# A change to a kernel

A Trainium2 kernel in raw Bass. Each change is traced through the code before it is run; then its result is given, and at the end why.

## The inputs

From the reference program:

~~~python
kernel_name = 'mk_seq_postln_d1_jaxref_r8_bd0da1'
_drawn_inputs = setup_inputs
def setup_inputs(seed: int=0):
    np.random.seed(seed)
    _w = jnp.asarray
    def _L0_attn_setup():
        import jax, jax.numpy as jnp
        import numpy as np
        B, T, D, H = (4, 256, 128, 16)
        HD = D // H
        EPS = 1e-05
        NEG = 10000000000.0
        key = jax.random.key(seed)
        k1, k2, k3 = jax.random.split(key, 3)
        return {'target': jax.random.normal(k1, (B, T, D), dtype=jnp.float32), 'w_qkv': jax.random.normal(k2, (D, 3 * D), dtype=jnp.float32) * 0.02, 'w_proj': jax.random.normal(k3, (D, D), dtype=jnp.float32) * (0.02 / np.sqrt(24.0)), 'b_proj': jnp.zeros((D,), dtype=jnp.float32), 'ln_gamma': jnp.ones((D,), dtype=jnp.float32), 'ln_beta': jnp.zeros((D,), dtype=jnp.float32)}
    _L0_attn_in = _L0_attn_setup()
    def _L0_ffn_setup():
        import jax, jax.numpy as jnp
        import numpy as np
        B, S, D, E, F = (2, 128, 128, 14, 256)
        key = jax.random.key(seed)
        k0, k1, k2, k3 = jax.random.split(key, 4)
        h = jax.random.normal(k0, (B, S, D), jnp.float32)
        gate_w = jax.random.normal(k1, (E, D), jnp.float32) * 0.02
        w1 = jax.random.normal(k2, (E, D, F), jnp.float32) * (1.0 / np.sqrt(D).astype(np.float32))
        b1 = jnp.zeros((E, F), jnp.float32)
        w2 = jax.random.normal(k3, (E, F, D), jnp.float32) * (1.0 / np.sqrt(F).astype(np.float32))
        b2 = jnp.zeros((E, D), jnp.float32)
        return {'h': h, 'gate_w': gate_w, 'w1': w1, 'b1': b1, 'w2': w2, 'b2': b2}
    _L0_ffn_in = _L0_ffn_setup()
    _d = {'L0_attn_target': _L0_attn_in['target'], 'L0_attn_w_qkv': _L0_attn_in['w_qkv'], 'L0_attn_w_proj': _L0_attn_in['w_proj'], 'L0_attn_b_proj': _L0_attn_in['b_proj'], 'L0_attn_ln_gamma': _L0_attn_in['ln_gamma'], 'L0_attn_ln_beta': _L0_attn_in['ln_beta'], 'L0_ffn_gate_w': _L0_ffn_in['gate_w'], 'L0_ffn_w1': _L0_ffn_in['w1'], 'L0_ffn_b1': _L0_ffn_in['b1'], 'L0_ffn_w2': _L0_ffn_in['w2'], 'L0_ffn_b2': _L0_ffn_in['b2']}
    _x0 = _d['L0_attn_target']
    _d['L0_attn_target'] = jax.random.normal(jax.random.fold_in(jax.random.key(seed), 1), (16, 256, 128), dtype=_x0.dtype)
    del _x0
    return _d
def setup_inputs(seed=0):
    import zlib
    import numpy as np
    out = dict(_drawn_inputs(seed))
    spreads = {'L0_attn_b_proj': (0.0, 0.1),
     'L0_attn_ln_gamma': (1.0, 0.2),
     'L0_attn_ln_beta': (0.0, 0.1),
     'L0_ffn_b1': (0.0, 0.349),
     'L0_ffn_b2': (0.0, 0.1)}
    factors = {'L0_attn_w_qkv': 8.0, 'L0_attn_w_proj': 8.0}
    for name, (base, spread) in spreads.items():
        noise = np.random.default_rng([zlib.crc32(name.encode()), seed]).standard_normal(out[name].shape)
        drawn = base * np.exp(spread * noise) if base else spread * noise
        out[name] = jnp.asarray(drawn.astype(out[name].dtype))
    for name, factor in factors.items():
        out[name] = (out[name] * factor).astype(out[name].dtype)
    return out
~~~

## The kernel

This version passes the check below. Parts that the changes do not touch are left out, as marked.

~~~python
from contextlib import ExitStack
import concourse.bass as bass
from concourse import mybir
F32 = mybir.dt.float32
BF16 = mybir.dt.bfloat16
U32 = mybir.dt.uint32
I32 = mybir.dt.int32
ALU = mybir.AluOpType
ACT = mybir.ActivationFunctionType
X = mybir.AxisListType.X
P = 128
H = 16
EPS = 1e-5
NEG = -1e30
def after(eng, sem, count):
    if not isinstance(count, int) or count > 0:
        eng.wait_ge(sem, count)
def transformer_layer(nc, x, w_qkv, w_proj, b_proj, ln_gamma, ln_beta, gate_w, w1, b1, w2, b2, out):
    B, T, D = x.shape
    E, _, F = w1.shape
    HD = D // H
    SCALE = float(HD) ** -0.5
    TT = T // P
# ... lines 24 to 56 left out
    with ExitStack() as ctx:
        def sb(name, shape, dt=F32):
            return ctx.enter_context(nc.sbuf_tensor(name, shape, dt))
        def ps(name, shape, dt=F32):
            return ctx.enter_context(nc.psum_tensor(name, shape, dt))
        def sem(name):
            return ctx.enter_context(nc.semaphore(name))
        ident = sb("ident", [P, P])
# ... lines 65 to 70 left out
        minus_half = sb("minus_half", [P, 4])
        warm = sb("warm", [P, 1])
# ... lines 73 to 134 left out
        x2_all = sb("x2_all", [P, B, TT * D])
# ... lines 136 to 146 left out
        tiles = sb("tiles", [P, E])
        ones_e = sb("ones_e", [P, E])
        tiles_end = sb("tiles_end", [P, E])
        ended = sb("ended", [P, E])
        skip = sb("skip", [P, E])
        skipped = sb("skipped", [P, E])
        n_ended = sb("n_ended", [P, 1])
        n_skipped = sb("n_skipped", [P, 1])
        tile_f = sb("tile_f", [P, 2])
        expert_part = sb("expert_part", [1, LISTED])
        block_part = sb("block_part", [1, LISTED])
        expert_sum = sb("expert_sum", [1, LISTED // XR])
        block_sum = sb("block_sum", [1, LISTED // 2])
# ... lines 160 to 165 stand in the diff
        esum = sb("esum", [P, NT])
        wgt = sb("wgt", [P, NT, 2])
        assert PIECE <= XR + YR
        tile_rows = sb("tile_rows", [P, XR + YR, ROW])
        rows = tile_rows[:, 0:XR]
        y_rows = tile_rows[:, XR:XR + YR]
        pad = tile_rows[:, 0:PIECE]
        rows_t = sb("rows_t", [P, HR, P])
        expert_now = probs[:, :, :].rearrange("p n q -> p (n q)")[:, 0:XR * SIZE].rearrange("p (s n) -> p s n", s=XR)
        hT = sb("hT", [P, HR, FC, P])
        got = [stack[:, :, :, :].rearrange("p r h q -> p (r h q)").bitcast(F32)[:, 0:NT * D].rearrange(
            "p (i d) -> p i d", d=D) for stack in (q_stack, k_stack)]
        late = probs[:, :, :].rearrange("p n q -> p (n q)")
        OUT = 4
        clipped = late[:, 0:2 * CH * D].rearrange("p (c i d) -> p c i d", c=2, d=D)
# ... lines 181 to 189 stand in the diff
        M_both = ps("M", [P, 1024])
        M = [M_both[:, 512 * i:512 * i + 512] for i in range(2)]
        O = ps("O", [P, 512])
        G = ps("G", [P, 512])
        M1_bf = M[1][:, :].bitcast(BF16)
        acc = [None, O, *(S[i // 2][:, (i % 2) * 512:(i % 2) * 512 + CH * D] for i in range(4)), M[0], G]
        first_acc = (G[:, 0:TT * D], M[1][:, 0:TT * D])
        def prepared(t):
            return (S[t][:, 0:T], S[t][:, 512:512 + 2 * T]) if t < 2 else (G[:, 0:T], G[:, 0:2 * T])
        def projected(t):
            return prepared(t)[1]
        hidden = [S[i // FC][:, (i % FC) * 512:(i % FC) * 512 + P] for i in range(2 * FC)]
        wqk_in = sem("wqk_in")
# ... lines 203 to 208 left out
        warmed = sem("warmed")
# ... lines 210 to 284 left out
        padded = sem("padded")
        rows_in = [sem(f"rows_in{i}") for i in range(XR)]
        sent = [sem(f"sent{i}") for i in range(YR)]
        rows_turned = sem("rows_turned")
        rows_copied = sem("rows_copied")
        expert_ready = sem("expert_ready")
        got_in = [sem(f"got_in{i}") for i in range(NCH)]
        minus_mean_done = sem("minus_mean_done")
        acc_done = sem("acc_done")
        diag_done = sem("diag_done")
        clipped_done = sem("clipped_done")
        x3_done = sem("x3_done")
        x3_last = sem("x3_last")
# ... lines 298 to 304 stand in the diff
        gelu_done = sem("gelu_done")
# ... lines 306 to 311 stand in the diff
        out_sent = [sem(f"out_sent{i}") for i in range(OUT)]
        first_in = sem("first_in")
        fin_last = sem("fin_last")
        def run(eng, body):
            for t in range(B + 6):
                body(t, t % R, t // R)
        def run_tiles(eng, body):
            for s in range(TILES + 5):
# ... lines 320 to 327 stand in the diff
                    if 0 <= c - lag < NCH:
                        stage(c - lag, (half - lag) % 2)
            for c in range(NCH + 4):
                body(c, c % 2)
        M_UNITS = [(1, 0, 2), (1, 2, 2), (0, 0, 4), (1, 4, 2), (1, 6, 2), (0, 4, 4)]
        NM = len(M_UNITS)
        assert NP == 8
        SELECTED = (3, 4, 5, 6)
        def s_unit(t, u):
            return (t - 3, u - 2) if u >= 2 else (t - 4, u + NP - 2)
        def pv_quad(t, u):
            return {2: (t - 4, 2), 3: (t - 4, 3), 5: (t - 3, 0), 7: (t - 3, 1)}.get(u)
        def stack_count(t):
            return 16 * 14 * (t // R + 1)
        def wait_apart(eng, sem, count, *more):
            if not isinstance(count, int):
                count = eng.to_reg(count)
            elif count <= 0:
                return
            eng.wait_ge(weights_in, 80)
            for s in (sem, *more):
                eng.wait_ge(s, count)
# ... lines 350 to 353 left out
        def experts_of(eng, turn):
            return eng.value_load(expert_word[0:1, bass.ds(turn, 1)], min_val=0, max_val=(1 << EXPERT_BITS * XR) - 1)
# ... lines 356 to 359 left out
        def _(sp):
# ... lines 361 to 379 left out
            def body(t, r, lap):
                if t + 1 >= R and on(t + 1):
                    after(sp, xT_ready, t + 2 - R)
                    sp.dma_start(xin[:, (r + 1) % R], x_tiles[t + 1]).then_inc(x_in[(r + 1) % R], 16)
                if on(t - 3):
                    after(sp, residuals, 2 * (t - 3 - R + 1))
                    sp.dma_start(xres[:, (r - 3) % R], x_tiles[t - 3]).then_inc(xres_in[(r - 3) % R], 16)
                if on(t):
                    after(sp, s_ready, NP * (t + 1 - R))
# ... lines 389 to 422 left out
                if t == B + 4:
                    sp.wait_ge(iotas, 6)
                    sp.dma_start(sorted_rows[bass.ds(E * REGION, P)], pad[:, 0]).then_inc(padded, 16)
            run(sp, body)
            sp.wait_ge(words_done, 2)
            def blocks_of(i):
                return sp.value_load(block_word[0:1, bass.ds(i, 1)], min_val=0, max_val=(1 << 2 * BLOCK_BITS) - 1)
            first_blocks = [blocks_of(i) for i in range(XR // 2)]
            blocks = [0]
            def load_rows(s, q, turn):
                if is_tile(s):
# ... lines 434 to 443 left out
                    sp.dma_start(rows[:, q], sorted_rows[bass.ds(n * P, P)]).then_inc(rows_in[q], 16)
            run_tiles(sp, load_rows)
            for q in range(YR):
                sp.wait_ge(sent[q], 16 * len(range(q, TILES, YR)))
            by_chunk = results.rearrange("(k p c i) d -> c k p i d", k=2, p=P, i=CH)
            for c in range(NCH):
                if c >= 2:
                    sp.wait_ge(got_in[c - 2], 32)
                if c == 0:
                    for k in range(2):
                        sp.dma_start(got[k][:, 0:TT], by_chunk[c, k, :, 0:TT]).then_inc(first_in, 16)
                    for k in range(2):
                        sp.dma_start(got[k][:, TT:CH], by_chunk[c, k, :, TT:CH]).then_inc(got_in[c], 16)
                else:
# ... lines 458 to 465 stand in the diff
            for i in range(OUT):
                sp.wait_ge(out_sent[i], 16 * len(range(i, NCH, OUT)))
        @block.gpsimd
        def _(pool):
            pool.memset(ident[:, :], 0.0).then_inc(consts, 1)
            pool.memset(minus_half[:, :], -0.5).then_inc(consts, 1)
            pool.wait_ge(consts, 2)
            pool.affine_select(out=ident[:, :], in_=ident[:, :], compare_op=ALU.not_equal, fill=1.0, base=0,
                               pattern=[[-1, P]], channel_multiplier=1).then_inc(consts, 1)
            pool.wait_ge(consts, 3)
            pool.tensor_copy(ident_bf[:, :], ident[:, :]).then_inc(consts, 1)
            pool.memset(zeroed(k_stack[:, 0]), 0).then_inc(keys_zeroed[0], 1)
# ... lines 478 to 508 left out
            def body(t, r, lap):
                for u in range(NP):
                    if u == 4 and on(t - 5):
                        pool.wait_ge(stats2_done, 2 * TT * (t - 4))
                        pool.tensor_scalar(var_eps2[:, :], moments2[:, :, 1], EPS, None, ALU.add).then_inc(var2_done, 1)
                        pool.tensor_scalar(neg_mean2[:, :], moments2[:, :, 0], -1.0, None, ALU.mult).then_inc(var2_done, 1)
                        pool.wait_ge(var2_done, 2 * (t - 4))
                        pool.tensor_tensor(rstd2[:, :], var_eps2[:, :], minus_half[:, 0:TT], ALU.pow).then_inc(rstd2_done, 1)
                        pool.wait_ge(rstd2_done, t - 4)
                        pool.tensor_tensor(centre2[:, :], neg_mean2[:, :], rstd2[:, :], ALU.mult).then_inc(centred2, 1)
# ... lines 519 to 526 left out
                    if u == 6 and on(t - 4):
                        after(pool, ys_done, t - 4)
                        pool.tensor_tensor(x_beta[:, :, :], xres[:, r], beta_all[:, None, :].broadcast_to([P, TT, D]),
                                           ALU.add).then_inc(residuals, 1)
                    if u == 0 and on(t - 5):
                        pool.wait_ge(stats_done, 2 * TT * (t - 4))
                        after(pool, ys_done, t - 5)
                        pool.tensor_scalar(var_eps[:, :], moments[:, :, 1], EPS, None, ALU.add).then_inc(var_done, 1)
                        pool.wait_ge(var_done, t - 4)
                        pool.tensor_tensor(rstd[:, :], var_eps[:, :], minus_half[:, 0:TT], ALU.pow).then_inc(rstd_done, 1)
                    for n in scatters(t, u) if on(t - 6) else ():
# ... lines 538 to 542 left out
                        pool.indirect_dma_start(sorted_rows, bass.IndirectOffsetOnAxis(
                            ap=row_no[:, q * 2 * TT + n:q * 2 * TT + n + 1], axis=0), x2[:, q, n % 2, n // 2], None).then_inc(scattered[q], 16)
                        if t == B + 5 and n == 0:
                            pool.wait_ge(pad_at_done, 1)
                            pool.wait_ge(iotas, 6)
                            pool.indirect_dma_start(sorted_rows, bass.IndirectOffsetOnAxis(ap=pad_at[0:E * PIECES, 0:1], axis=0),
                                                    pad[0:E * PIECES].rearrange("p j d -> p (j d)"), None).then_inc(pieces_sent, 16)
                    if u == (0 if early(t) else 3) and on(t):
# ... lines 551 to 553 left out
                        pool.tensor_tensor(part_l[:, r], rest[:, :, :], part_m[:, r], ALU.subtract).then_inc(l_split, 1)
# ... lines 555 to 560 left out
                    if u == 5 and on(t - 4):
                        if t == 4:
                            pool.wait_ge(weights_in, 80)
                        pool.wait_ge(xres_in[r], 16 * ((t - 4) // R + 1))
                        after(pool, y_ready, t - 4)
                        pool.tensor_tensor(x_bproj[:, :, :], xres[:, r], bproj_all[:, None, :].broadcast_to([P, TT, D]),
                                           ALU.add).then_inc(residuals, 1)
            run(pool, body)
            def send(s, q, turn):
                if is_tile(s - 5):
                    slot = (s - 5) % YR
                    pool.wait_ge(y_biased, s - 4)
                    pool.indirect_dma_start(results, bass.IndirectOffsetOnAxis(ap=y_rows[:, slot, D:ROW].bitcast(U32), axis=0),
# ... lines 574 to 601 stand in the diff
                    if on(s):
                        act.wait_ge(s_ready, NP * s + n + 1)
                        after(act, pv_done, 4 * s - 4 + n // 2 + 1)
                        act.activation(probs[:, n].rearrange("p (a q) -> p a q", a=2),
                                       S[n % 2][:, :].rearrange("p (a q) -> p a q", a=2)[:, :, 0:T + P], ACT.Exp,
                                       scale=SCALE).then_inc(exp_done, 1)
                    if u == 1 and on(t) and t > 2:
                        act.wait_ge(xT_ready, t + 1)
                        act.copy(xT[:, r], G[:, 0:T]).then_inc(xT_copied, 1)
                    if u == (0 if early(t) else 2) and on(t):
                        act.wait_ge(qk_ready, t + 1)
                        if t >= R:
                            act.wait_ge(stacked[r], stack_count(t - R))
# ... lines 615 to 630 left out
                    if u == 3 and on(t - 4):
                        act.wait_ge(pv_done, 4 * (t - 3))
                        after(act, o_turned, 2 * (t - 4))
# ... lines 634 to 638 left out
                    if u == 5 and on(t - 5):
                        act.wait_ge(centred2, t - 4)
                        after(act, scattered[(r - 5) % R], 16 * 2 * TT * ((t - 5) // R))
                        after(act, x2_kept, t - 5)
                        for i in range(TT):
                            last = act.activation(x2[:, (r - 5) % R, 0, i, 0:D], ys[:, i], ACT.Identity, bias=centre2[:, i:i + 1],
                                                  scale=rstd2[:, i:i + 1])
# ... lines 646 to 652 left out
                    if u == 7 and on(t - 2):
                        act.wait_ge(shift_turned, t - 1)
                        after(act, shifted, 32 * (t - 1 - R))
                        act.copy(shift_t[:, (r - 2) % R], M1_bf[0:2 * H * TT, 0:P]).then_inc(shift_copied, 1)
                        if t == 2:
                            act.wait_ge(shift_copied, t - 1)
                            act.dma_start(q_stack[SHIFT:P:TILE, 0], shift_t[0:2 * NP * TT, 0]).then_inc(shifted, 16)
                    if u == 7 and on(t - 5):
                        act.wait_ge(x2_done, t - 4)
                        act.copy(x2[:, (r - 5) % R, 1, :, 0:D], x2[:, (r - 5) % R, 0, :, 0:D]).then_inc(x2_twice, 1)
                        act.copy(x2_all[:, t - 5].rearrange("p (i d) -> p i d", i=TT), x2[:, (r - 5) % R, 0, :, 0:D]).then_inc(x2_kept, 1)
                    if u == 7 and on(t - 3):
                        act.wait_ge(pv_done, 4 * (t - 3) + 2)
# ... lines 666 to 672 stand in the diff
                if is_tile(s):
                    act.wait_ge(rows_turned, s + 1)
                    after(act, h_ready, FC * (s - HR + 1))
                    act.copy(rows_t[:, s % HR], (G, O)[s % 2][:, 0:P]).then_inc(rows_copied, 1)
                if is_tile(s - 2):
                    after(act, layer2_done, s - 2 - HR + 1)
                    for f in range(FC):
                        act.wait_ge(h_ready, FC * (s - 2) + f + 1)
                        act.activation(hT[:, (s - 2) % HR, f], hidden[s % 2 * FC + f], ACT.Gelu,
# ... lines 682 to 688 stand in the diff
                        act.wait_ge(stacked[i], stack_count(B - R + i))
                if 0 <= n < 2 * NT:
# ... lines 691 to 712 stand in the diff
            dve.memset(ones_bf[:, :], 1.0).then_inc(numbered, 1)
            dve.memset(ones_e[:, :], 1.0).then_inc(numbered, 1)
            dve.memset(seen[0], 0.0).then_inc(seen_done, 1)
            for e in range(E):
                dve.memset(expert_no[:, e:e + 1], float(e)).then_inc(numbered, 1)
            dve.wait_ge(xT_ready, 1)
            dve.tensor_copy(xT[:, 0], prepared(0)[0]).then_inc(xT_copied, 1)
            dve.wait_ge(wqk_in, 16)
            for a in range(2):
                last = dve.tensor_copy(wqk[:, :, D // 2 * a:D // 2 * a + D // 2].rearrange("p w (d g) -> p w d g", d=HD),
                                       wqk_raw[:, 0:2 * D].rearrange("p (w g a d) -> p w a d g", w=2, g=NP, a=2)[:, :, a])
            last.then_inc(consts_v, 1)
            def fold_ident():
# ... lines 726 to 729 left out
            def numbers():
                dve.wait_ge(numbered, 2 + E)
                for a in range(2):
                    dve.tensor_scalar(region_bf[TILE * a:TILE * a + TILE, :], expert_no[TILE * a:TILE * a + TILE, :],
                                      float(REGION // P - 1 + 2 * a), None, ALU.mult).then_inc(numbered, 1)
# ... lines 735 to 746 left out
            def split(t, r):
                dve.wait_ge(h_split, t + 1)
                after(dve, l_split, t)
                dve.tensor_tensor(rest[:, :, :], projected(t).rearrange("p (w q) -> p w q", w=2), part_h[:, r],
                                  ALU.subtract).then_inc(rest_left, 1)
# ... lines 752 to 755 left out
            def place_pieces():
# ... lines 757 to 761 left out
                dve.tensor_scalar(piece_skip[:, :], piece_no[:, :], float(REGION - P), None, ALU.mult).then_inc(pieces_placed, 1)
                dve.wait_ge(pieces_placed, 2)
                dve.wait_ge(numbered, 3 + E + 2 + XR + 2)
                dve.scalar_tensor_tensor(out=piece_first[:, :], in0=tile_no[:, :], scalar=float(PIECE), in1=piece_skip[:, :],
                                         op0=ALU.mult, op1=ALU.add).then_inc(pieces_placed, 1)
            def body(t, r, lap):
# ... lines 768 to 786 left out
                def reduce(i):
                    if not on(t - 2):
                        return
                    half, g0, ng = M_UNITS[i]
                    dve.wait_ge(m_ready, NM * (t - 2) + i + 1)
                    if i == 0:
                        after(dve, shift_made, t - 4)
                    dve.tensor_reduce(row_max[:, (r - 2) % R, :, g0:g0 + ng, half],
# ... lines 795 to 797 left out
                def invert_sums(i):
                    dve.wait_ge(o_turned, 2 * (t - 4) + i + 1)
                    dve.reciprocal(inv_sum[:, i], turned_heads(i)[:, :, HD]).then_inc(inverted, 1)
                def normalise_heads(i):
                    dve.wait_ge(inverted, 2 * (t - 4) + i + 1)
                    after(dve, on_turned, t - 4)
                    dve.tensor_tensor(heads[:, i].rearrange("p (h d) -> p h d", h=H), turned_heads(i)[:, :, 0:HD],
                                      inv_sum[:, i, :, None].broadcast_to([P, H, HD]), ALU.mult).then_inc(o_normed, 1)
# ... lines 806 to 809 left out
                def number_rows():
                    dve.wait_ge(rank_read, t - 5)
                    n = (r - 6) % R
                    with nc.allow_low_precision("whole numbers"):
                        dve.tensor_reduce(row_no[:, n * 2 * TT:(n + 1) * 2 * TT],
                                          row_chosen[:, :, :, :].rearrange("p i k e -> p (i k) e"), X, ALU.add).then_inc(row_ready, 1)
# ... lines 816 to 818 left out
                if on(t - 6):
# ... lines 820 to 823 left out
                    dve.tensor_tensor(both[:, q, 0:TT], chosen[:, :, 0], chosen[:, :, 1], ALU.add).then_inc(both_done, 1)
# ... lines 825 to 827 left out
                if on(t - 5):
                    wait_apart(dve, stats_done, (2 * TT) * (t - 5) + TT)
                    for i in range(TT):
                        dve.bn_aggr(moments[:, i], stats[:, i]).then_inc(stats_done, 1)
                if on(t - 6):
                    dve.wait_ge(rank_ready, t - 5)
                    dve.tensor_tensor(row_chosen[:, :, :, :], chosen[:, :, :, :],
                                      O[:, 0:TT * E].rearrange("p (i e) -> p i e", i=TT)[:, :, None, :].broadcast_to([P, TT, 2, E]),
                                      ALU.mult).then_inc(rank_read, 1)
# ... lines 837 to 839 left out
                    with nc.allow_low_precision("counts are small"):
                        dve.tensor_reduce(seen[1 - q], both[:, q].rearrange("p k e -> p e k"), X, ALU.add).then_inc(seen_done, 1)
                        if t == B + 5:
                            dve.tensor_reduce(seen_wide[:, :, :], both[:, q].rearrange("p k e -> p e k")[:, :, None, :].broadcast_to(
                                [P, E, PIECES, TT + 1]), X, ALU.add).then_inc(seen_widened, 1)
                reduce(1)
                if on(t - 5):
                    dve.wait_ge(stats_done, 2 * TT * (t - 4))
                    for i in range(TT):
                        dve.scalar_tensor_tensor(out=yg[:, i], in0=y[:, i], scalar=moments[:, i, 0:1], in1=gamma_all[:, :],
                                                 op0=ALU.subtract, op1=ALU.mult).then_inc(yg_done, 1)
# ... lines 851 to 853 left out
                if on(t - 5):
# ... lines 855 to 857 left out
                    for i in range(TT):
                        last = dve.scalar_tensor_tensor(out=ys[:, i], in0=yg[:, i], scalar=rstd[:, i:i + 1], in1=x_beta[:, i],
                                                        op0=ALU.mult, op1=ALU.add)
# ... lines 861 to 868 left out
                if on(t - 5):
                    after(dve, centred2, t - 5)
                    wait_apart(dve, stats2_done, (2 * TT) * (t - 5) + TT)
                    for i in range(TT):
                        dve.bn_aggr(moments2[:, i], stats2[:, i]).then_inc(stats2_done, 1)
# ... lines 874 to 883 left out
                if on(t - 5):
                    after(dve, scattered[(r - 5) % R], 16 * 2 * TT * ((t - 5) // R))
                    dve.tensor_copy(x2[:, (r - 5) % R, :, :, D].bitcast(U32),
                                    place[:, t - 5].rearrange("p i k -> p k i")).then_inc(placed, 1)
                if on(t - 2):
                    dve.wait_ge(m_reduced, NM * (t - 1))
                    after(dve, shift_turned, t - 4)
                    b = (r - 2) % R
                    dve.tensor_scalar(shift[:, b, 0], row_max[:, b], -1.0, None, ALU.mult).then_inc(shift_hi, 1)
                    dve.wait_ge(shift_hi, t - 1)
                    dve.scalar_tensor_tensor(out=shift[:, b, 1], in0=row_max[:, b], scalar=-1.0, in1=shift[:, b, 0],
                                             op0=ALU.mult, op1=ALU.subtract).then_inc(shift_made, 1)
# ... lines 896 to 903 left out
                if on(t - 4):
                    dve.wait_ge(proj_ready, t - 3)
                    dve.wait_ge(residuals, 2 * (t - 4) + 1)
                    after(dve, yg_done, TT * (t - 4))
                    dve.tensor_tensor(y[:, :, :], G[:, 0:T].rearrange("p (i d) -> p i d", i=TT), x_bproj[:, :, :],
                                      ALU.add).then_inc(y_ready, 1)
            run(dve, body)
            dve.wait_ge(counts_ready, 1)
            dve.tensor_scalar(rounded[:, :], G[:, 0:E], float(P - 1), None, ALU.add).then_inc(table, 1)
            dve.wait_ge(table, 1)
            dve.tensor_scalar(tiles_i[:, :], rounded[:, :], P.bit_length() - 1, None, ALU.arith_shift_right).then_inc(table, 1)
            wait_apart(dve, table, 2)
            dve.tensor_copy(tiles[:, :], tiles_i[:, :]).then_inc(table, 1)
            dve.wait_ge(table, 3)
            dve.tensor_tensor_scan(tiles_end[:, :], ones_e[:, :], tiles[:, :], 0.0, ALU.mult, ALU.add).then_inc(table, 1)
            dve.tensor_scalar(skip[:, :], tiles[:, :], -1.0, float(REGION // P), ALU.mult, ALU.add).then_inc(table, 1)
            dve.wait_ge(top_done, TT * B)
            tv = top_v_all[:, :, :, :].rearrange("p b i k -> p (b i) k")
# ... lines 922 to 928 stand in the diff
            dve.wait_ge(table, 6)
            dve.tensor_tensor(skipped[:, :], ended[:, :], skip[:, :], ALU.mult).then_inc(table, 1)
            dve.tensor_reduce(n_ended[:, :], ended[:, :], X, ALU.add).then_inc(table, 1)
            dve.wait_ge(table, 8)
            dve.tensor_reduce(n_skipped[:, :], skipped[:, :], X, ALU.add).then_inc(table, 1)
            dve.tensor_scalar(tile_f[:, 0:1], n_ended[:, :], float(E - 1), None, ALU.min).then_inc(tile_f_done, 1)
            dve.wait_ge(table, 9)
            dve.tensor_tensor(tile_f[:, 1:2], tile_no[:, :], n_skipped[:, :], ALU.add).then_inc(tile_f_done, 1)
            dve.wait_ge(tile_turned, 1)
            dve.tensor_tensor(expert_part[:, :].rearrange("p (i q) -> p i q", q=XR),
                              G[0:1, 0:LISTED].rearrange("p (i q) -> p i q", q=XR),
                              expert_unit[:, None, :].broadcast_to([1, LISTED // XR, XR]), ALU.mult).then_inc(tile_parts, 1)
            dve.scalar_tensor_tensor(out=block_part[:, :].rearrange("p (i q) -> p i q", q=2),
                                     in0=G[0:1, P:P + LISTED].rearrange("p (i q) -> p i q", q=2), scalar=float(E * (REGION // P)),
                                     in1=block_unit[:, None, :].broadcast_to([1, LISTED // 2, 2]),
                                     op0=ALU.min, op1=ALU.mult).then_inc(tile_parts, 1)
            dve.wait_ge(tile_parts, 2)
            dve.tensor_reduce(expert_sum[:, :], expert_part[:, :].rearrange("p (i q) -> p i q", q=XR), X, ALU.add).then_inc(tile_sums, 1)
            dve.tensor_reduce(block_sum[:, :], block_part[:, :].rearrange("p (i q) -> p i q", q=2), X, ALU.add).then_inc(tile_sums, 1)
            dve.wait_ge(tile_sums, 2)
            dve.tensor_copy(expert_word[:, :], expert_sum[:, :]).then_inc(words_done, 1)
# ... lines 950 to 958 stand in the diff
            dve.wait_ge(pv_done, 4 * B)
            word = [0]
            def layers(s, q, turn):
                if is_tile(s):
                    if q == 0:
                        word[0] = experts_of(dve, turn)
                    e = expert(word[0], q)
                    after(dve, y_biased, s - XR + 1)
                    dve.tensor_copy(expert_now[:, q], experts[:, bass.ds(e * SIZE, SIZE)]).then_inc(expert_ready, 1)
                if is_tile(s - 1):
                    after(dve, sent[(s - 1) % YR], 16 * ((s - 1) // YR))
                    dve.wait_ge(rows_turned, s)
                    dve.tensor_copy(y_rows[:, (s - 1) % YR, D:ROW].bitcast(U32),
                                    rows[:, (s - 1) % XR, D:ROW].bitcast(U32)).then_inc(ids_copied, 1)
                if is_tile(s - 5):
                    dve.wait_ge(layer2_done, s - 4)
                    dve.tensor_tensor(y_rows[:, (s - 5) % YR, 0:D], M[(s - 5) % 2][:, 0:D], expert_now[:, (s - 5) % XR, AT_B2:AT_W2],
                                      ALU.add).then_inc(y_biased, 1)
            run_tiles(dve, layers)
            def clip(c, half):
                after(dve, x3_done, c - 1)
                if c == 0:
                    for i in range(2):
                        dve.wait_ge(acc_done, i + 1)
                        dve.tensor_scalar(clipped[:, half, TT * i:TT * i + TT], first_acc[i].rearrange("p (i d) -> p i d", d=D), 100.0, -100.0,
                                          ALU.min, ALU.max).then_inc(clipped_done, 1)
                else:
# ... lines 986 to 1026 stand in the diff
            def scores(t, r, s, n):
                after(pe, exp_done, NP * s + n - 1)
                if n == 0:
                    pe.wait_ge(shifted, 32 * (s + 1))
                    if t == 3:
                        pe.wait_ge(numbered, 2 + E + 2 + XR + 2)
                        pe.wait_ge(rest_left, 2)
                b = s % R
                for half, at, nq in ((0, 0, T), (1, T, P)):
                    for a in range(2):
                        rows = slice(TILE * a, TILE * a + TILE)
                        last = pe.matmul(S[n % 2][:, 512 * a + at:512 * a + at + nq], k_stack[rows, b, n, half * P:half * P + P],
                                         q_stack[rows, b, n, T - nq:T], start=(half == 0), stop=True, skip_group_check=True)
# ... lines 1040 to 1047 left out
            def maxima(t, r, i):
                half, g0, ng = M_UNITS[i]
                keys = P * (half + 1)
# ... lines 1051 to 1060 left out
                after(pe, m_reduced, NM * (t - 2) + i)
                for j in range(ng):
                    for a in range(2):
                        rows = slice(TILE * a, TILE * a + TILE)
                        pe.matmul(M[a][:, j * keys:j * keys + keys], q_stack[rows, b, g0 + j, half * P:half * P + P],
# ... lines 1066 to 1073 left out
            def values(t, r, s, k):
                after(pe, masked, len(SELECTED) * s + len([n for n in SELECTED if n <= 2 * k + 1]))
# ... lines 1076 to 1080 left out
                if k % 2 == 0:
                    after(pe, o_copied, 2 * s + k // 2)
                b = s % R
                at = (k % 2) * T
                for half, of, nq in ((0, 0, T), (1, T, P)):
                    for j in range(4):
                        h = 4 * k + j
                        last = pe.matmul(O[32 * j:32 * j + 32, at + T - nq:at + T], v_aug[:, b, half, h],
                                         probs[:, h // 2, (h % 2) * (T + P) + of:(h % 2) * (T + P) + of + nq],
                                         start=(half == 0), stop=(half == 1), skip_group_check=True)
                last.then_inc(pv_done, 1)
            def turn_heads(t, i):
                for k in range(4):
                    last = pe.transpose(G[:, k * P:k * P + P], heads_t[:, k, i * P:i * P + P], ident[:, :])
                last.then_inc(o_turned, 1)
            def turn_x(t, r, lap):
# ... lines 1097 to 1101 left out
                for i in range(TT):
                    last = pe.transpose(prepared(t)[0][:, i * P:i * P + P], xin[:, r, i], ident[:, :])
# ... lines 1104 to 1111 left out
            def body(t, r, lap):
                for u in range(NP):
# ... lines 1114 to 1129 left out
                    if u == 0 and t <= 2:
                        project(t, r)
                        if t == 1:
                            turn_x(2, 2, 0)
                            pe.wait_ge(weights_in, 80)
                            pe.transpose(M[0][:, 0:E], gate_raw[:, :], ident[0:E, 0:E]).then_inc(gate_turned, 1)
# ... lines 1136 to 1188 left out
                    if u == 6 and on(t - 5):
# ... lines 1190 to 1192 left out
                        after(pe, index_done, TT * (t - 5))
                        for i in range(TT):
                            last = pe.transpose(M[0][:, i * P:i * P + P], x2[:, (r - 5) % R, 0, i, 0:D], ident[:, :])
                        last.then_inc(x2T_ready, 1)
                    if u == 6 and on(t - 4):
                        pe.wait_ge(o_normed, 2 * (t - 3))
                        for i in range(TT):
                            last = pe.transpose(G[:, i * P:i * P + P], heads[:, i], ident[:, :])
# ... lines 1201 to 1208 left out
            for w in range(2):
                last = pe.transpose(G[0:1, w * P:w * P + P], tile_f[:, w:w + 1], ident[:, :])
# ... lines 1211 to 1216 left out
            def layers(s, q, turn):
                if is_tile(s):
                    pe.wait_ge(rows_in[q], 16 * (turn + 1))
                    after(pe, rows_copied, s - 1)
                    pe.transpose((G, O)[s % 2][:, 0:P], rows[:, q, 0:D], ident[:, :]).then_inc(rows_turned, 1)
                if is_tile(s - 2):
                    pe.wait_ge(rows_copied, s - 1)
                    pe.wait_ge(expert_ready, s - 1)
                    after(pe, gelu_done, FC * (s - 3))
# ... lines 1226 to 1228 left out
                if is_tile(s - 4):
                    pe.wait_ge(gelu_done, FC * (s - 3))
                    after(pe, y_biased, s - 5)
# ... lines 1232 to 1238 left out
            def residual(to, b, nb):
                pe.matmul(to, ident[:, :], x2_all[:, b:b + nb, :].rearrange("p b n -> p (b n)"), start=True, stop=False,
                          skip_group_check=True)
            pe.wait_ge(rows_copied, TILES)
            residual(first_acc[0], 0, 1)
            residual(acc[1][:, :], 2, 2)
            pe.wait_ge(gelu_done, FC * TILES)
            for c in range(2, NCH - 2):
                residual(acc[c][:, :], 2 * c, 2)
            pe.wait_ge(y_biased, TILES)
            residual(first_acc[1], 1, 1)
            residual(acc[NCH - 2][:, :], 2 * (NCH - 2), 2)
            pe.wait_ge(diag_done, 2 * NT)
            for c in range(NCH):
                if c == 2:
                    pe.wait_ge(clipped_done, 1)
                    residual(acc[NCH - 1][:, :], 2 * (NCH - 1), 2)
                for i in range(CH):
                    if i == 0 or (c == 0 and i == TT):
                        pe.wait_ge(first_in if c == 0 and i == 0 else got_in[c], 32)
                    n = CH * c + i
# ... lines 1260 to 1262 left out
                    if i == CH - 1 or (c == 0 and i == TT - 1):
# ... lines 1264 to 1285 left out
~~~

## The check

Each version is built for the chip and then run in the instruction-level simulator with its race detector on. The run must end, and the outputs must be finite and agree with the reference within bounds. A version can fail by a data race, a semaphore race, a deadlock, NaN or inf, wrong values, a read of memory that it has not written, or a refusal by the build. The simulator fills memory that was never written with NaN and refuses most reads of bytes that still belong to an earlier tile.

## Change 1, to the kernel above

~~~diff
--- before.py
+++ after.py
@@ -160,6 +160,7 @@
         expert_word = sb("expert_word", [1, LISTED // XR], I32)
         block_word = sb("block_word", [1, LISTED // 2], I32)
         CH = 2 * TT
+        STEPS = 5
         NCH = NT // CH
         diff = sb("diff", [P, NT])
         exp2 = sb("exp2", [P, NT])
@@ -181,9 +182,11 @@
         fin = late[:, 2 * CH * D:(2 + OUT) * CH * D].rearrange("p (c i d) -> p c i d", c=OUT, d=D)
         minus_mean = sb("minus_mean", [P, 2, CH])
         stats3 = sb("stats3", [P, CH, 6])
-        moments3 = sb("moments3", [P, CH, 2])
+        moments3 = sb("moments3", [P, 2, CH, 2])
+        var_eps3 = sb("var_eps3", [P, 2, CH])
         root3 = sb("root3", [P, 2, CH])
-        eps = sb("eps", [P, 1])
+        inverse3 = sb("inverse3", [P, CH])
+        half_root3 = sb("half_root3", [P, CH])
         neg_mean3 = sb("neg_mean3", [P, 2, CH])
         rstd3 = sb("rstd3", [P, 2, CH])
         S = [ps(f"S{i}", [P, 1024]) for i in range(2)]
@@ -298,7 +301,6 @@
         negated = sem("negated")
         stats3_done = sem("stats3_done")
         ids_copied = sem("ids_copied")
-        diff_done = sem("diff_done")
         exp2_done = sem("exp2_done")
         wt = sem("wt")
         h_ready = sem("h_ready")
@@ -306,6 +308,7 @@
         y_biased = sem("y_biased")
         layer2_done = sem("layer2_done")
         moe_aggr = sem("moe_aggr")
+        moe_var = sem("moe_var")
         moe_root = sem("moe_root")
         moe_rstd = sem("moe_rstd")
         fin_done = sem("fin_done")
@@ -320,8 +323,6 @@
                 body(s, s % XR, s // XR)
         def x3(c, i):
             return x2_all[:, 2 * c + i // TT, (i % TT) * D:(i % TT) * D + D]
-        def rows_of(c):
-            return x2_all[:, bass.ts(c, 2), :].rearrange("p b (i d) -> p (b i) d", d=D)
         def run_chunks(eng, *stages):
             def body(c, half):
                 for lag, stage in stages:
@@ -458,8 +459,9 @@
                     for k in range(2):
                         sp.dma_start(got[k][:, bass.ts(c, CH)], by_chunk[c, k]).then_inc(got_in[c], 16)
             def store(c, half):
-                wait_apart(sp, fin_done, c + 1)
-                if c == NCH - 1:
+                if c < NCH - 1:
+                    wait_apart(sp, fin_done, c + 1)
+                else:
                     sp.wait_ge(fin_last, 1)
                 sp.dma_start(out_chunks[c], fin[:, c % OUT]).then_inc(out_sent[c % OUT], 16)
             run_chunks(sp, (4, store))
@@ -574,28 +576,31 @@
                                             y_rows[:, slot, 0:D], None, bounds_check=2 * N - 1, oob_is_err=False).then_inc(sent[slot], 16)
             run_tiles(pool, send)
             def add_up(c, half):
-                residual = rows_of(c)
-                first, end = 0, CH if c < NCH - 2 else TT
+                residual = x2_all[:, bass.ts(c, 2), :].rearrange("p b (i d) -> p (b i) d", d=D)
+                first = 0
                 if c == 0:
                     pool.wait_ge(clipped_done, 1)
                     pool.tensor_tensor(residual[:, 0:TT], clipped[:, half, 0:TT], residual[:, 0:TT], ALU.add)
                     first = TT
-                if c < NCH - 1:
-                    pool.wait_ge(clipped_done, c + 2)
-                    pool.tensor_tensor(residual[:, first:end], clipped[:, half, first:end], residual[:, first:end],
-                                       ALU.add).then_inc(x3_done, 1)
-            def scale_mean(c, half):
-                if c < NCH - 2:
-                    after(pool, fin_done, c - 1)
-                    pool.wait_ge(moe_rstd, c + 1)
-                    pool.wait_ge(negated, c + 1)
-                    pool.tensor_tensor(minus_mean[:, half], neg_mean3[:, half], rstd3[:, half], ALU.mult).then_inc(minus_mean_done, 1)
-            run_chunks(pool, (1, add_up), (3, scale_mean))
+                end = CH - 1 if c < NCH - 2 else TT
+                if c == NCH - 1:
+                    return
+                pool.wait_ge(clipped_done, c + 2)
+                pool.tensor_tensor(residual[:, first:end], clipped[:, half, first:end], residual[:, first:end], ALU.add).then_inc(x3_done, 1)
+            def invert(c, half):
+                if c >= NCH - 2:
+                    return
+                after(pool, fin_done, c - 1)
+                pool.wait_ge(moe_var, c + 1)
+                pool.tensor_tensor(rstd3[:, half], var_eps3[:, half], minus_half[:, :], ALU.pow).then_inc(moe_rstd, 1)
+                wait_apart(pool, moe_rstd, c + 1)
+                pool.wait_ge(negated, c + 1)
+                pool.tensor_tensor(minus_mean[:, half], neg_mean3[:, half], rstd3[:, half], ALU.mult).then_inc(minus_mean_done, 1)
+            run_chunks(pool, (1, add_up), (2, invert))
         @block.scalar
         def _(act):
             act.wait_ge(consts, 4)
             act.activation(warm[:, :], minus_half[:, 0:1], ACT.Exp).then_inc(warmed, 1)
-            act.activation(eps[:, :], minus_half[:, 0:1], ACT.Copy, scale=-2 * EPS).then_inc(warmed, 1)
             def body(t, r, lap):
                 for u in range(NP):
                     s, n = s_unit(t, u)
@@ -666,7 +671,7 @@
                         after(act, o_turned, 2 * (t - 3))
                         act.copy(heads_t[:, 0:2], O[:, :].rearrange("p (k q) -> p k q", k=2)).then_inc(o_copied, 1)
             run(act, body)
-            act.wait_ge(diff_done, 1)
+            act.wait_ge(wt, 1)
             act.activation(exp2[:, :], diff[:, :], ACT.Exp).then_inc(exp2_done, 1)
             act.activation(warm[:, :], minus_half[:, 0:1], ACT.Gelu).then_inc(warmed, 1)
             def layers(s, q, turn):
@@ -682,7 +687,7 @@
                                        bias=expert_now[:, (s - 2) % XR, AT_B1 + f:AT_B1 + f + 1]).then_inc(gelu_done, 1)
                 n = s - XR
                 if n == 0:
-                    act.wait_ge(wt, 3)
+                    act.wait_ge(wt, 4)
                     act.wait_ge(pv_done, 4 * B)
                     act.wait_ge(v_ready, B)
                     for i in range(R):
@@ -691,22 +696,27 @@
                     act.activation(diag[:, n], ident[:, :], ACT.Copy, scale=wgt[:, n // 2, n % 2:n % 2 + 1]).then_inc(diag_done, 1)
             run_tiles(act, layers)
             def finish(c, half):
+                if c == NCH - 1:
+                    return
                 if c < NCH - 2:
                     act.wait_ge(minus_mean_done, c + 1)
                 else:
-                    act.wait_ge(moe_rstd, 2 * c - (NCH - 2) + 2)
+                    act.wait_ge(moe_rstd, NCH - 2 + STEPS)
                 after(act, out_sent[c % OUT], 16 * (c // OUT))
-                for i in range(CH if c < NCH - 1 else TT):
+                for i in range(CH):
                     last = act.activation(fin[:, c % OUT, i], x3(c, i), ACT.Identity, bias=minus_mean[:, half, i:i + 1],
                                           scale=rstd3[:, half, i:i + 1])
                 last.then_inc(fin_done, 1)
-            def root(c, half):
+            def negate(c, half):
+                if c >= NCH - 2:
+                    act.wait_ge(moe_var, c + 1)
+                    act.activation(root3[:, half], var_eps3[:, half], ACT.Sqrt).then_inc(moe_root, 1)
+                    return
                 act.wait_ge(moe_aggr, c + 1)
-                after(act, moe_rstd, c - 1)
-                act.activation(root3[:, half], moments3[:, :, 1], ACT.Sqrt, bias=eps[:, 0:1]).then_inc(moe_root, 1)
-            act.wait_ge(warmed, 3)
-            act.activation(warm[:, :], eps[:, :], ACT.Sqrt).then_inc(warmed, 1)
-            run_chunks(act, (2, root), (3, finish))
+                after(act, minus_mean_done, c - 1)
+                act.mul(neg_mean3[:, half], moments3[:, half, :, 0], -1.0).then_inc(negated, 1)
+            act.activation(warm[:, :], ident[:, 0:1], ACT.Sqrt).then_inc(warmed, 1)
+            run_chunks(act, (2, negate), (3, finish))
         @block.vector
         def _(dve):
             dve.memset(zeroed(q_stack[:, 0]), 0).then_inc(queries_zeroed[0], 1)
@@ -922,7 +932,7 @@
             dve.wait_ge(counts_ready, 2)
             dve.wait_ge(pieces_placed, 3)
             dve.tensor_tensor(pad_at[0:E * PIECES], O[0:E * PIECES, 0:1], piece_first[0:E * PIECES], ALU.add).then_inc(pad_at_done, 1)
-            dve.tensor_tensor(diff[:, :], tv[:, :, 1], tv[:, :, 0], ALU.subtract).then_inc(diff_done, 1)
+            dve.tensor_tensor(diff[:, :], tv[:, :, 1], tv[:, :, 0], ALU.subtract).then_inc(wt, 1)
             dve.wait_ge(table, 5)
             dve.wait_ge(numbered, 3 + E + 2 + XR + 2)
             dve.tensor_scalar(ended[:, :], tiles_end[:, :], tile_no[:, 0:1], None, ALU.is_le).then_inc(table, 1)
@@ -950,9 +960,9 @@
             dve.tensor_copy(block_word[:, :], block_sum[:, :]).then_inc(words_done, 1)
             dve.wait_ge(exp2_done, 1)
             dve.tensor_scalar(esum[:, :], exp2[:, :], 1.0, None, ALU.add).then_inc(wt, 1)
-            dve.wait_ge(wt, 1)
+            dve.wait_ge(wt, 2)
             dve.reciprocal(wgt[:, :, 0], esum[:, :]).then_inc(wt, 1)
-            dve.wait_ge(wt, 2)
+            dve.wait_ge(wt, 3)
             dve.tensor_tensor(wgt[:, :, 1], wgt[:, :, 0], exp2[:, :], ALU.mult).then_inc(wt, 1)
             dve.wait_ge(words_done, 2)
             dve.wait_ge(experts_in, 16 * (3 * E + FC))
@@ -986,41 +996,57 @@
                     dve.wait_ge(acc_done, c + 2)
                     dve.tensor_scalar(clipped[:, half], acc[c][:, :].rearrange("p (i d) -> p i d", d=D), 100.0, -100.0,
                                       ALU.min, ALU.max).then_inc(clipped_done, 1)
+                wait_apart(dve, clipped_done, c + 2)
+                if c < NCH - 2:
+                    dve.tensor_tensor(x3(c, CH - 1), clipped[:, half, CH - 1], x3(c, CH - 1), ALU.add).then_inc(x3_last, 1)
             def measure(c, half):
-                residual = rows_of(c)
-                first = CH if c < NCH - 2 else TT if c == NCH - 2 else 0
-                if first < CH:
+                first = CH - 1
+                if c >= NCH - 2:
+                    first = TT if c == NCH - 2 else 0
+                    residual = x2_all[:, bass.ts(c, 2), :].rearrange("p b (i d) -> p (b i) d", d=D)[:, first:CH]
                     dve.wait_ge(clipped_done, c + 2)
-                    dve.tensor_tensor(residual[:, first:CH], clipped[:, half, first:CH], residual[:, first:CH], ALU.add).then_inc(x3_last, 1)
-                    dve.wait_ge(x3_last, c - (NCH - 2) + 1)
-                if first > 0:
-                    dve.wait_ge(x3_done, c + 1)
-                for i in range(CH):
+                    dve.tensor_tensor(residual, clipped[:, half, first:CH], residual, ALU.add).then_inc(x3_last, 1)
+                wait_apart(dve, x3_last, c + 1)
+                for i in reversed(range(CH)):
+                    if i == first - 1:
+                        dve.wait_ge(x3_done, c + 1)
                     last = dve.bn_stats(stats3[:, i], x3(c, i))
                 last.then_inc(stats3_done, 1)
                 wait_apart(dve, stats3_done, c + 1)
-                after(dve, moe_root, c)
+                after(dve, negated, min(c, NCH - 2))
                 for i in range(CH):
-                    last = dve.bn_aggr(moments3[:, i], stats3[:, i])
+                    last = dve.bn_aggr(moments3[:, half, i], stats3[:, i])
                 last.then_inc(moe_aggr, 1)
                 dve.wait_ge(moe_aggr, c + 1)
                 after(dve, minus_mean_done, c - 1)
-                dve.tensor_scalar(neg_mean3[:, half], moments3[:, :, 0], -1.0, None, ALU.mult).then_inc(negated, 1)
-            def invert(c, half):
-                dve.wait_ge(moe_root, c + 1)
+                dve.tensor_scalar(var_eps3[:, half], moments3[:, half, :, 1], EPS, None, ALU.add).then_inc(moe_var, 1)
+            def invert_last(c, half):
+                done = NCH - 2 + STEPS * (c - (NCH - 2))
+                dve.wait_ge(moe_root, c - (NCH - 2) + 1)
+                dve.wait_ge(minus_mean_done, NCH - 2)
+                dve.reciprocal(inverse3[:, :], root3[:, half]).then_inc(moe_rstd, 1)
+                dve.wait_ge(moe_rstd, done + 1)
+                dve.scalar_tensor_tensor(out=half_root3[:, :], in0=inverse3[:, :], scalar=0.5, in1=var_eps3[:, half],
+                                         op0=ALU.mult, op1=ALU.mult).then_inc(moe_rstd, 1)
+                dve.wait_ge(moe_rstd, done + 2)
+                dve.scalar_tensor_tensor(out=inverse3[:, :], in0=root3[:, half], scalar=0.5, in1=half_root3[:, :],
+                                         op0=ALU.mult, op1=ALU.add).then_inc(moe_rstd, 1)
+                dve.wait_ge(moe_rstd, done + 3)
                 after(dve, fin_done, c - 1)
-                dve.reciprocal(rstd3[:, half], root3[:, half]).then_inc(moe_rstd, 1)
-                if c >= NCH - 2:
-                    dve.wait_ge(moe_rstd, 2 * c - (NCH - 2) + 1)
-                    dve.wait_ge(negated, c + 1)
-                    dve.tensor_tensor(minus_mean[:, half], neg_mean3[:, half], rstd3[:, half], ALU.mult).then_inc(moe_rstd, 1)
-                if c == NCH - 1:
+                dve.reciprocal(rstd3[:, half], inverse3[:, :]).then_inc(moe_rstd, 1)
+                dve.wait_ge(moe_rstd, done + 4)
+                if c == NCH - 2:
+                    dve.scalar_tensor_tensor(out=minus_mean[:, half], in0=moments3[:, half, :, 0], scalar=-1.0, in1=rstd3[:, half],
+                                             op0=ALU.mult, op1=ALU.mult).then_inc(moe_rstd, 1)
+                else:
                     dve.wait_ge(out_sent[c % OUT], 16 * (c // OUT))
-                    for i in range(TT, CH):
-                        last = dve.tensor_scalar(fin[:, c % OUT, i], x3(c, i), moments3[:, i, 0:1], rstd3[:, half, i:i + 1],
+                    for i in range(CH):
+                        last = dve.tensor_scalar(fin[:, c % OUT, i], x3(c, i), moments3[:, half, i, 0:1], rstd3[:, half, i:i + 1],
                                                  ALU.subtract, ALU.mult)
                     last.then_inc(fin_last, 1)
-            run_chunks(dve, (1, clip), (3, invert), (2, measure))
+            run_chunks(dve, (1, clip), (2, measure))
+            for c in (NCH - 2, NCH - 1):
+                invert_last(c, c % 2)
         @block.tensor
         def _(pe):
             pe.wait_ge(consts, 4)
~~~

### Trace

**Step 1. Inventory, in diff order.**
- `STEPS = 5` is new.
- SBUF: `moments3` becomes `[P, 2, CH, 2]`; `var_eps3`, `inverse3`, `half_root3` are new; `eps` is removed.
- Semaphores: `diff_done` is dropped and `moe_var` added. `rows_of` is dropped.
- SP `store`: the last chunk waits only for `fin_last`.
- Pool: `add_up` ends at `CH - 1` for c < 6. `scale_mean` (lag 3) becomes `invert` (lag 2), with `pow`.
- ACT: the `eps` activation and the `warmed` 3 wait go; the `wt` waits become 1 and 4; `root` becomes `negate`; `finish` skips the last chunk.
- DVE: `diff` increments `wt`; `clip` adds row 3; `measure` is reordered and writes `var_eps3`; `invert_last` runs after the chunk loop.

**Step 2. Constants.** B = 16 and TT = 2, so NT = 32, CH = 4, NCH = 8. `minus_half` is `[P, 4]`, matching `var_eps3[:, half]`. The new SBUF is 32 + 32 + 16 + 16 bytes less 4 for `eps`, before padding: small. The total is not formable from the printed lines.

**Step 3. The `wt` counts.** `diff` gives 1, `esum` 2, `reciprocal` 3, the product 4. ACT's exp waits 1, DVE waits 2 and 3, and diag waits 4. All increments come from DVE, in order. ACT's exp runs before `esum`, which waits for `exp2_done`. The counts agree.

**Step 4. Who adds which row of x3?**
- c = 0: Pool adds 0:2 after `clipped_done` 1, then 2:3 after 2. DVE adds row 3.
- c = 3: Pool adds 0:3 after 5, DVE row 3.
- c = 6: Pool adds 0:2, DVE `residual` 2:4 in `measure`.
- c = 7: Pool returns, DVE adds 0:4.

Every row is added once and the slices are disjoint. `x3_last` reaches c+1 for c = 0..5 in `clip`, then 7 and 8 in `measure`. Since `clip(c+1)` precedes `measure(c)`, the count may already be c+2; the increments are DVE's own and in order, so c+1 still proves row 3 of chunk c.

**Step 5. Reads of those rows.** `measure` runs i = 3, 2, 1, 0. For c < 6 the `x3_done` c+1 wait falls at i = 2, for c = 6 at i = 1 (value 7), and for c = 7 never, where DVE owns all rows. `x3_done` receives 7 increments. Can PE still be reading x2_all when row 3 is overwritten? The add follows `wait_apart(dve, clipped_done, c + 2)`, whose clip waited for `acc_done`; PE's residual matmul for that accumulator precedes its last matmul. Chunk 7's residual, issued at c == 2, reads only chunk 7. No overlap.

**Step 6. Reuse of `clipped`.** `clip(c)` waits `x3_done` c-1, covering Pool's read of chunk c-2. DVE's own row-3 read of c-2 completed at `measure(c-2)`'s `x3_last` wait, which comes before `clip(c)`. For chunks 6 and 7 the halves 0 and 1 have no later clip.

**Step 7. `stats3`, `moments3`, `var_eps3`.** `last` in the reversed loop is i = 0, issued last, so `stats3_done` c+1 covers all four rows. `bn_aggr` waits `negated` min(c, 6). `negate` increments only for c < 6, so 6 is reachable at c = 6 and c = 7. The previous user of that half, chunk c-2, is covered. `var_eps3[:, half]` is rewritten after `minus_mean_done` c-1, meaning `invert(c-2)` has read it. At c = 7 this asks for 6, all that Pool gives. Reachable.

**Step 8. Pool `invert`.** At c = 0 it waits `moe_var` 1, writes `rstd3`, waits `moe_rstd` 1 and `negated` 1, then writes `minus_mean`. The explicit wait supplies the completion order that the Trainium skill's GPSIMD page demands where another core wrote the bytes. At c = 5 it waits `fin_done` 4: `finish(3)` was the last ACT reader of half 1. Both operands are SBUF. `neg_mean3` is rewritten by `negate(c)` only after `minus_mean_done` c-1.

**Step 9. Does a wait cycle form in the loop?** Per trip: DVE does clip(k-1), measure(k-2); Pool add_up(k-1), invert(k-2); ACT negate(k-2), finish(k-3). At k = 5, measure(3) needs negated 3 (negate(2), trip 4), minus_mean_done 2 (invert(1), trip 3) and x3_done 4 (add_up(3), trip 5, issued after invert(2)). invert(2) needs moe_var 3, negated 3 and fin_done 1, all earlier. ACT's negate(3) needs moe_aggr 4 and minus_mean_done 2; finish(2) needs invert(2). Every edge points backwards.

**Step 10. The tail.** ACT's negate(6) waits `moe_var` 7, giving `moe_root` 1; negate(7) waits 8 from measure(7), issued before either `invert_last`. `invert_last(6)`: `done` = 6. DVE produces 7, 8, 9, 10 and 11, waiting for 7 to 10; `finish(6)` waits 6 + 5 = 11. It needs `fin_done` 5, from finish(4), which ACT issues before negate(6). `invert_last(7)`: `done` = 11, producing 12 to 15, waiting `fin_done` 6 from finish(5), issued before finish(6). No cycle.

**Step 11. Two engines increment `moe_rstd`: a semaphore race?** DVE first waits `minus_mean_done` NCH - 2 = 6, and each of those follows Pool's own `moe_rstd` wait. Pool's six increments and six waits are thus over before DVE's first increment.

**Step 12. Tail hazards and arithmetic.** The second write of `inverse3` follows wait `done + 2`, after its reader. Chunk 7 rewrites it after wait 10. `var_eps3` is read after `moe_root`, which follows `moe_var`. The formula is 1 / (0.5·root + 0.5·v/root), a Newton refinement of the square root, with EPS already in v. `minus_mean` is -mean·rstd. Chunk 7 applies (x - mean)·rstd to all four rows, so `finish` may skip it.

**Step 13. `fin` slots.** Chunk 7 uses slot 3 and waits `out_sent[3]` 16, from store(3). store(7) waits `fin_last` 1. store(6) waits `fin_done` 7, reached by the seven finishes. finish(6) waits `out_sent[2]` 16.

**Step 14. Table warm-up.** `warm` is now written from `ident[:, 0:1]`, zeros and a one, so Sqrt is finite. `ident` was complete at `consts` 4 and diag reads it already. `eps` is no longer read in any printed line. The removed `warmed` 3 wait ordered the `eps` read and the overwrite of `warm`; the Sqrt write to `warm` is now ordered after the earlier ones by ACT's `rows_turned` waits in the tile loop, since PE's transposes there wait for ACT's `rows_copied`. Any `warmed`, `eps` or `diff_done` use in left-out lines is not visible.

**Step 15. Weighing.** No hazard followed to a failure. The riskiest new access is DVE's rewrite of `rstd3` and `minus_mean` in `invert_last` across engines, closed by `dve.wait_ge(minus_mean_done, NCH - 2)` with `after(dve, fin_done, c - 1)`. Remaining doubt lies in unseen lines and the two-engine `moe_rstd`. The forecast is a pass.

Verdict before the run: it passes the check (chance of passing: 88 in 100).

### Result

The version passed the check. It also gave the right result on a Trainium2 chip.

## Why change 1 passed

A near version failed with a data race:

~~~text
RaceCondition: Single-core race (core 0)
WRITE(var_eps3) without proper synchronization with prior op READ(var_eps3) which is Pool instruction #464, but this WRITE is only synchronized with Pool instructions through #463.
Prior Instruction I-3047 :  PL TensorTensor wait:S[moe_var]>=6 out=[dt.float32@rstd3_set+4:[[8, 128], [1, 4]]] in=[dt.float32@var_eps3_set+4:[[8, 128], [1, 4]], dt.float32@minus_half_set:[[4, 128], [1, 4]]] op=AluOpType.pow  update:S[moe_rstd]++1
[cut]
~~~

From that version to this one:

~~~diff
--- before.py
+++ after.py
@@ -1014,11 +1014,10 @@
                 last.then_inc(stats3_done, 1)
                 wait_apart(dve, stats3_done, c + 1)
-                if c < NCH - 1:
-                    after(dve, negated, c)
+                after(dve, negated, min(c, NCH - 2))
                 for i in range(CH):
                     last = dve.bn_aggr(moments3[:, half, i], stats3[:, i])
                 last.then_inc(moe_aggr, 1)
                 dve.wait_ge(moe_aggr, c + 1)
-                after(dve, minus_mean_done, min(c, NCH - 2) - 1)
+                after(dve, minus_mean_done, c - 1)
                 dve.tensor_scalar(var_eps3[:, half], moments3[:, half, :, 1], EPS, None, ALU.add).then_inc(moe_var, 1)
             def invert_last(c, half):
~~~

The easiest place to break is chunk 7's write of `var_eps3[:, half]`, with half 1. Its previous user is chunk 5, and Pool's `invert(5)` reads that half in the `pow`. In `measure(7)`, `after(dve, minus_mean_done, c - 1)` asks for 6. The sixth increment comes from `invert(5)`'s multiply, which follows `wait_apart(pool, moe_rstd, c + 1)`, so that `pow` has completed.

The near version used `min(c, NCH - 2) - 1`, which is 5 at c = 7. That proves only `invert(4)`. The message names the pair on Pool's side: #464 waits `moe_var` >= 6, reads `var_eps3` at +4 and writes `rstd3` at +4, which is `invert(5)`. The write was synchronized only through #463. In Pool's order `add_up(6)` stands between `invert(4)` and `invert(5)`, so #463 is likely its add, which `measure(6)`'s wait for `x3_done` 7 covers. The DVE write is chunk 7's, the only later one to that half.

The other changed line adds no needed order. At c = 6 the near version had already waited `negated` 6, which covers `negate(5)`'s read of `moments3` for chunk 7.

The deciding rule, that a rewrite on another engine, with no barrier between, must wait for a count that is reached only once the last reader has completed, comes from the code and the message. Six `minus_mean_done` increments exist, and `invert(5)` needs nothing that DVE issues after this wait, so the stronger wait cannot hang.

The trace in hindsight. The forecast was right. Step 7 decided it: at c = 7 the wait asks for 6, which covers `invert(5)`. Step 15 ranked the tail rewrite of `rstd3` and `minus_mean` as riskiest, while the near version broke at step 7's wait.

Step 9 is false in "add_up(3), trip 5, issued after invert(2)": with lag 1, `add_up(3)` runs in trip 4, before `invert(2)` of that trip. The edge still points backwards.

Step 14 left `warmed`, `eps` and `diff_done` in unprinted lines open, and step 15 doubted the two-engine `moe_rstd`. The check's pass settles these for the simulator, and the separate chip run gave the right result.

To carry over. When the last chunks of a double-buffered loop take another path, recount each reuse wait at the final chunk: a clamp that suits one semaphore can leave another one short of the half's last reader.
